# A change to a kernel

A Trainium2 kernel in raw Bass. Each change is traced through the code before it is run; then its result is given, and at the end why.

## The inputs

The reference program's inputs, by name, type and shape:

~~~text
x: float32 [1, 2048, 256]
ctx_768: float32 [1, 1601, 192]
mask_BxS2_bf1: bool [1, 1601]
L0_xattn_g_norm: float32 [256]
L0_xattn_null_kv: float32 [2, 64]
L0_xattn_Wq: float32 [256, 1024]
L0_xattn_Wkv: float32 [192, 2048]
L0_xattn_Wout: float32 [1024, 256]
L0_xattn_g_out: float32 [256]
L0_ffn_k0: bool [512, 1024]
L0_ffn_k1: bool [1024, 1024]
L0_ffn_k2: bool [1024, 256]
L0_ffn_s0: float32 []
L0_ffn_s1: float32 []
L0_ffn_s2: float32 []
~~~

## The kernel

This version passes the check below. Parts that the changes do not touch are left out, as marked.

~~~python
from contextlib import ExitStack
import concourse.bass as bass
from concourse import mybir
F32 = mybir.dt.float32
F32R = mybir.dt.float32r
U8 = mybir.dt.uint8
ALU = mybir.AluOpType
ACT = mybir.ActivationFunctionType
AX = mybir.AxisListType
P = 128
SEQ, DIM = 2048, 256
CTX, CDIM = 1601, 192
HEADS, HD = 16, 64
INNER = HEADS * HD
PAIRS = HEADS // 2
QT = SEQ // P
QB, QW = 4, 512
DC = DIM // P
KEYS = CTX + 1
KT = (KEYS + P - 1) // P
KPAD = KT * P
NULL_TILE, NULL_ROW = CTX // P, CTX % P
CAUG = CDIM + 2
C1 = CAUG - P
KCH = KPAD // 4
# ... lines 26 to 28 left out
MXJ = 4 * MXF + 1
QH = QT // 2
SW = QW // 2
FF = 1024
FK = FF // P
EPS = 1e-5
SCALE = float(HD) ** -0.5
# ... lines 36 to 40 left out
BY_VECTOR = {QB * PAIRS - 1: (5, 6, 7, 8)}
BY_TENSOR = {b: (12,) for b in range(QB * PAIRS - QB, QB * PAIRS - 1)} | {QB * PAIRS - 1: (11, 12)}
assert STEPS % 2 == 0 and (STEPS - RING // 2) % RING == 0
# ... lines 44 to 50 stand in the diff
REST_AT = {0: 9, 1: 12, 2: 9, 3: 8}
W1_AT = {17: (0, 1, 2), 18: (3, 4, 5), 21: (6,), 22: (7,)}
W0_AT = {17: (0, 1), 18: (2, 3)}
ONE_SUM = QB * PAIRS - 2
ALL_BY_VECTOR = CYCLES * (PAIRS - 1) + 18
def maxima_jobs(dn, qb, plain=False):
    at = MXJ - 1 if plain else REST_AT[qb]
    order = list(range(at)) + [MXJ - 1] + list(range(at, MXJ - 1))
    return [(dn, qb, i, k) for k, i in enumerate(order)]
def plan_pair(first, last):
    plan = [{"pre": [], "post": [], "C": [], "spare": []} for _ in range(CYCLES)]
# ... lines 62 to 78 left out
    for c in range(CYCLES):
        jobs = []
        if not last:
            jobs += [("K", 1, i) for i in range(4) if K_AT[i] == c] + [("Q", 1, i) for i in range(4) if Q_AT[i] == c]
# ... lines 83 to 87 left out
        for job in jobs:
            assert c not in (0, 7, 13, 20)
            plan[c]["spare"].append((y, job))
            y += 1
        if last and c in C_AT:
            assert x >= len(stream)
# ... lines 94 to 98 left out
PLAN_LAST, X_LAST, Y_LAST, _ = plan_pair(False, True)
assert X_FIRST == X_PAIR and THIRD_FIRST == THIRD_PAIR
def plan_head():
# ... lines 102 to 108 stand in the diff
        order += queries(c)
    for job in maxima_jobs(0, 0, True):
        order += [("SA",) + job, next(values)]
    for job in maxima_jobs(0, 1)[:HEAD_SA]:
        order += [("SA",) + job, next(values)]
        if job[3] == 0:
            order += [("MX", 0)]
# ... lines 116 to 122 stand in the diff
            x += 1
        else:
            out.append((y, job))
# ... lines 126 to 135 left out
def sums_of(b):
    return [kt for kt in range(KT) if kt not in BY_VECTOR.get(b, ()) + BY_TENSOR.get(b, ())]
def adds_of(b):
    tiles = sums_of(b)
    if b >= ONE_SUM:
        return [(0, tiles[0:2])] + [(0, (kt,)) for kt in tiles[2:]]
    chains = [(0, tiles[0:2]), (1, tiles[2:4])] + [(i % 2, (kt,)) for i, kt in enumerate(tiles[4:])]
# ... lines 143 to 145 left out
def freed_by(b, kt):
    return sums_until(b) + next(k for k, (_, tiles) in enumerate(adds_of(b)) if kt in tiles) + 1
def sums_job(plan, dn, qb):
    return next(y for at in plan for y, job in at["spare"] if job == ("L", dn, qb))
def seeds_until(step):
    k, odd = divmod(step, 2)
    if k < ALL_BY_VECTOR:
        return k + 1, 2 * k + 1 + odd
# ... lines 154 to 166 left out
def rows(g):
    return slice(HD * g, HD * g + HD)
def quarter(q):
    return slice(32 * q, 32 * q + 32)
def xattn_ffn_kernel(nc, x, ctx_in, mask, g_norm, null_kv, wq, wkv, wout, g_out, k0, k1, k2, s0, s1, s2, out):
    v_dram = nc.dram_tensor("v_scratch", [PAIRS, P, KT, P], F32, kind="Internal").ap()
# ... lines 173 to 176 left out
    with ExitStack() as es:
        def psum(name, shape):
            return es.enter_context(nc.psum_tensor(name, shape, F32))
        def sem(name):
            return es.enter_context(nc.semaphore(name))
        start = (nc.sbuf_base + 63) // 64 * 64
        at = {"": start}
        def sb(name, shape, dt=F32, region=""):
            size = 1
            for n in shape[1:]:
                size *= n
            size = (size * (1 if dt == U8 else 4) + 63) // 64 * 64
            t = nc.alloc_sbuf_tensor_at(name, shape, dt, offset=at[region])
            at[region] += size
            return t
# ... lines 192 to 212 left out
        wkp1 = [sb(f"wkp1_{u}", [C1, P]) for u in range(2)]
        qh, ql, kh, kl = [], [], [], []
        def operands(u):
            qh.append(sb(f"qh{u}", [P, SEQ], F32R))
            ql.append(sb(f"ql{u}", [P, SEQ], F32R))
            kh.append(sb(f"kh{u}", [P, KPAD], F32R))
            kl.append(sb(f"kl{u}", [P, KPAD], F32R))
# ... lines 220 to 223 left out
        cT0 = sb("cT0", [P, KPAD])
        cT1 = sb("cT1", [C1, KPAD])
        end_tail0 = at["tail1"] = at["head"] = at[""]
# ... lines 227 to 231 left out
        at["vp0"] = at[""]
        vp = [sb("vp0", [P, KT, P]), vp1]
        acc = [sb(f"acc{r}", [P, 2, QW]) for r in range(2)]
# ... lines 235 to 241 stand in the diff
        xs = sb("xs", [P, QT, DIM], region="head")
        mask8 = sb("mask8", [KT, P], U8, region="head")
        maskf = sb("maskf", [KT, P], region="head")
        grow = sb("grow", [DC, P], region="head")
        m13 = sb("m13", [P, KT], region="head")
        st = sb("st", [P, QT, 6], region="head")
        mv = sb("mv", [P, QT, 2], region="head")
        sd = sb("sd", [P, QT], region="head")
        rs = sb("rs", [P, QT], region="head")
        assert at["head"] <= end_head
        k0raw = sb("k0raw", [P, 2 * DC, FF], U8, region="spent")
        k1raw = sb("k1raw", [P, FK, FF], U8, region="spent")
        k2raw = sb("k2raw", [P, FK, DIM], U8, region="spent")
        gout = sb("gout", [P, DIM], region="spent")
        wo_sb = sb("wo_sb", [P, PAIRS, DIM], region="spent")
        at["sum"] = at["spent"]
        hf = [sb(f"hf{r}", [P, QW], region="spent") for r in range(2)]
        assert at["spent"] <= end_tail0, (at["spent"], end_tail0)
        xres = sb("xres", [P, QT, DIM], region="tail0")
        w0 = sb("w0", [P, DC, FF], F32R, region="tail0")
        w1 = [sb("w1_0", [P, FF], F32R, region="tail0")]
# ... lines 263 to 266 left out
        assert at["tail0"] <= end_spent, (at["tail0"], end_spent)
        at["late"] = end_all
        attn = [sb(f"attn{r}", [P, DIM], region="spent") for r in range(2)]
        assert at["spent"] <= end_tail0, (at["spent"], end_tail0)
        at["odd"] = end_all + (FK - 2) * FF * 4
        w1 += [sb(f"w1_{k}", [P, FF], F32R, region="late") for k in range(1, FK)]
# ... lines 273 to 278 stand in the diff
        ylo = sb("ylo", [P, DC, QW], F32R, region="tail1")
        h0hi = sb("h0hi", [P, FK, QW], F32R, region="tail1")
        assert at["tail1"] <= end_early
        h0lo = sb("h0lo", [P, FK, QW], F32R, region="tail1")
        assert at["tail1"] <= end_early + 3 * 2 * QW * 4
# ... lines 284 to 286 left out
        assert at["tail1"] <= end_all, (at["tail1"], end_all)
# ... lines 288 to 301 left out
        ps_v = [ps_s[1][:, g, :] for g in range(2)]
        ps_t = ps_o
        ps_f = [ps_x[:, 0, :], ps_x[:, 1, :], ps_s[1][:, 0, :]]
# ... lines 305 to 312 stand in the diff
        null_set = sem("null_set")
        maskf_made, maskT_made, m13_made, keybias_made = sem("maskf_made"), sem("maskT_made"), sem("m13_made"), sem("keybias_made")
        flag_made = sem("flag_made")
        ctx_masked = sem("ctx_masked")
        tr_made, tr_free = sem("tr_made"), sem("tr_free")
        vh_made, vh_free = sem("vh_made"), sem("vh_free")
        v_stored = [sem(f"v_stored{r}") for r in range(2)]
# ... lines 320 to 380 left out
        def pair_loop(eng, body):
            body(FIRST_PAIR, PLAN_FIRST, True, False)
            for n in range(1, PAIRS - 1):
# ... lines 384 to 389 left out
        def load_pair_weights(eng, n, u):
            c = n * P
            eng.dma_start(wqp[:, :, :], wq[:, bass.ds(c, P)].rearrange("(c p) n -> p c n", p=P)).then_inc(w_loaded[u], 16)
            eng.dma_start(wkp0[u][:, :], wkv[0:P, bass.ds(c, P)]).then_inc(w_loaded[u], 16)
            eng.dma_start(wkp1[u][0:CDIM - P, :], wkv[P:CDIM, bass.ds(c, P)]).then_inc(w_loaded[u], 16)
        @block.sync
        def _(sp):
            half = NULL_TILE // 2
            for h in range(2):
                tiles = slice(h * half, (h + 1) * half)
                sp.dma_start(ctxA[:, tiles, 0:CDIM], ctx_in[0, h * half * P:(h + 1) * half * P, :].rearrange("(t p) c -> p t c", p=P)).then_inc(ld_ctx[h], 16)
            sp.wait_ge(clear_ctx, 2)
            sp.dma_start(mask8[0:NULL_TILE, :], mask[0, 0:NULL_TILE * P].rearrange("(t p) -> t p", p=P)).then_inc(ld_mask, 16)
            sp.dma_start(mask8[NULL_TILE:KT, 0:NULL_ROW], mask[:, NULL_TILE * P:CTX]).then_inc(ld_mask, 16)
            sp.dma_start(ctxA[0:NULL_ROW, NULL_TILE, 0:CDIM], ctx_in[0, NULL_TILE * P:CTX, :]).then_inc(ld_ctx[2], 16)
# ... lines 405 to 408 left out
            sp.wait_ge(init, 4)
            row = CDIM - P
            for u in range(2):
                sp.dma_start(wkp1[u][row:row + 1, :].rearrange("a (h d) -> a h d", h=2),
# ... lines 413 to 430 stand in the diff
                sp.dma_start(m_dram[n, qb].rearrange("g (t w) -> (g t) w", w=P), rowbuf[qb % 2][:, :]).then_inc(shift_stored, 16)
            def spread_shift(n, qb):
                b = blocks(n, qb)
# ... lines 434 to 438 left out
                sp.dma_start(shift[qb % 2][:, :, :], m_dram[n, qb].unsqueeze(0).broadcast_to([P, 2, QW])).then_inc(shift_set[qb], 16)
# ... lines 440 to 442 left out
            def store_sums(n, qb):
                b = blocks(n, qb)
                sp.wait_ge(s_copied, b + 1)
                for g in range(2):
                    sp.dma_start(s_dram[n, qb, g].rearrange("(h w) -> h w", w=SW), s_sb[g * HD:g * HD + HD:32, :]).then_inc(s_stored, 16)
# ... lines 448 to 455 left out
            def spread_rec(n, qb):
                b = blocks(n, qb)
                sp.wait_ge(r_stored, 16 * (b + 1))
                for g in range(2):
                    sp.dma_start(rb[rows(g), :], r_dram[n, qb, g, :].unsqueeze(0).broadcast_to([HD, QW])).then_inc(r_loaded, 16)
# ... lines 461 to 466 stand in the diff
                    store_v(job[1] // 2)
                    stores += 1
                    if stores == 1:
                        spread_shift(0, 0)
                elif job[0] == "MX":
                    store_shift(0, 0)
# ... lines 473 to 478 stand in the diff
            def body(pair, plan, first, last):
                n, half, u = pair
                nn, nhalf, nu = after(pair)
# ... lines 482 to 488 left out
                if not last:
                    sp.dma_start(vp[nu][:, :, :], v_dram[nn]).then_inc(v_loaded[nu], 16)
# ... lines 491 to 504 left out
                if last:
                    sp.wait_ge(o_stored[0], 16 * (2 * PAIRS - 1))
# ... lines 507 to 513 left out
                if last:
                    sp.wait_ge(y0_var, 2)
                    sp.wait_ge(o_stored[1], 16 * (2 * PAIRS - 1))
# ... lines 517 to 536 left out
            for r in range(2):
                sp.wait_ge(o_stored[r], 16 * 2 * PAIRS)
# ... lines 539 to 547 left out
        def _(gp):
            gp.memset(ctxA[:, NULL_TILE, :], 0.0).then_inc(clear_ctx, 1)
# ... lines 550 to 552 left out
            gp.affine_select(out=ident[:, :], in_=ident[:, :], compare_op=ALU.not_equal, fill=1.0, base=0,
                             pattern=[[-1, P]], channel_multiplier=1).then_inc(ident_made, 1)
            gp.memset(ones[:, :], 1.0).then_inc(init, 1)
# ... lines 556 to 562 stand in the diff
            gp.memset(epscol[:, :], EPS)
            gp.memset(minus_one[:, :], -1.0)
            gp.memset(minus_half[:, :], -0.5)
            gp.memset(eps2col[:, :], EPS * EPS).then_inc(init, 1)
            gp.memset(ctxA[:, 0:NULL_TILE, CDIM + 1:CAUG], 0.0).then_inc(null_set, 1)
            gp.wait_ge(clear_ctx, 1)
            gp.affine_select(out=ctxA[:, NULL_TILE, CDIM + 1:CAUG], in_=ctxA[:, NULL_TILE, CDIM + 1:CAUG],
                             compare_op=ALU.not_equal, fill=1.0, base=-NULL_ROW, pattern=[[0, 1]],
                             channel_multiplier=1).then_inc(null_set, 1)
            gp.memset(mx[:, :, :], 0.0).then_inc(init, 1)
            def add(n, u, qb, k):
# ... lines 574 to 576 left out
                terms = [prob[:, slot(u, KT * qb + kt), :, :] for kt in tiles]
# ... lines 578 to 617 left out
            gp.sem_inc(sums_p, 1)
            gp.wait_ge(init, 6)
            pair_loop(gp, body)
            def root(i, r, n):
                gp.wait_ge(cv_made, n + 1)
                gp.tensor_tensor(cve[i % 2][:, r:r + 1], cmv[i % 2][:, r, 1:2], epscol[:, :], ALU.add).then_inc(cve_made, 1)
                gp.wait_ge(cve_made, n + 1)
                gp.tensor_tensor(crs[i % 2][:, r:r + 1], cve[i % 2][:, r:r + 1], minus_half[:, 0:1], ALU.pow).then_inc(crs_made, 1)
# ... lines 626 to 634 left out
        def _(act):
            act.sem_inc(p_made, S_BUFS)
            act.sem_inc(f_free, 3)
            def spare(c, j, job, pair):
                at = y_count(j, pair)
                ps = y_bank(c, j, pair)
                if job[0] in "KQ":
                    nxt, _, nu = after(pair)
                    act.wait_ge(y_job_made, at + 1)
                    if job[0] == "K":
                        cols = slice(job[2] * KCH, (job[2] + 1) * KCH)
                        act.activation(kh[nu][:, cols], ps[:, 0:KCH], ACT.Copy).then_inc(k_hi, 1)
                    else:
                        cols = slice(job[2] * QW, (job[2] + 1) * QW)
                        act.activation(qh[nu][:, cols], ps[:, :], ACT.Copy).then_inc(q_hi, 1)
                elif job[0] == "MX":
                    _, dn, qb = job
# ... lines 652 to 656 left out
                    act.activation(rowbuf[qb % 2][:, :], ps[0:8, 0:P], ACT.Copy, scale=-1.0).then_inc(row_made, 1)
                    act.wait_ge(row_made, b + 1)
                    act.sem_inc(y_job_free, 1)
                else:
                    _, dn, qb = job
# ... lines 662 to 665 left out
                    act.activation(s_sb[:, :], ps[:, 0:SW], ACT.Copy).then_inc(s_copied, 1)
                    act.wait_ge(s_copied, b + 1)
                    act.sem_inc(y_job_free, 1)
            def copy_o(n, qb, first):
# ... lines 670 to 673 left out
                act.activation(o_sb[qb % 2][:, :], ps_o[qb % 2][:, :], ACT.Copy).then_inc(o_copied, 1)
            def evac_v(h):
                kt, half = h // 2, h % 2
                act.wait_ge(vh_made, h + 1)
                if half == 0 and kt >= 2:
                    act.wait_ge(v_stored[kt % 2], 16 * (kt // 2))
                act.activation(vsb[kt % 2][:, half * 512:(half + 1) * 512], ps_v[h % 2],
                               ACT.Copy).then_inc(vh_free, 1)
            roots = iter(range(4))
            def root():
                c = next(roots)
# ... lines 685 to 690 stand in the diff
                if job[0] == "CT":
                    i = job[1]
                    tiles = min(2, KT - 2 * i)
                    cols = slice(2 * i * P, (2 * i + tiles) * P)
                    act.wait_ge(tr_made, i + 1)
                    act.activation(cT0[:, cols], ps_tr[i % 2][:, 0:tiles * P], ACT.Copy)
# ... lines 697 to 702 stand in the diff
                    act.wait_ge(tr_made, i + 1)
                    for c in range(DC):
                        copied = act.activation(xT[:, c, t * P:(t + 2) * P], ps_tr[i % 2][:, c * 2 * P:(c + 1) * 2 * P],
                                                ACT.Copy, scale=gcol[:, c:c + 1])
                    copied.then_inc(tr_free, 1)
                elif job[0] == "V":
                    if job[2]:
                        evac_v(job[1])
                elif job[0] != "SA":
                    spare(0, n, ("MX", 0, 0) if job[0] == "MX" else (job[0], 0, job[1]), None)
                    if job in (("K", 1), ("K", 2)):
                        root()
                    if job == ("K", 3):
                        act.wait_ge(gcol_made, 1)
            def load_ffn_weights(i):
                if i == 0:
                    act.wait_ge(k_lo, 4 * PAIRS)
                    act.wait_ge(q_lo, QB * PAIRS)
                    act.dma_start(k1raw[:, :, :], k1.rearrange("(c p) n -> p c n", p=P)).then_inc(ld_raw, 16)
                elif i == 1:
                    act.dma_start(k0raw[:, :, :], k0.rearrange("(c p) n -> p c n", p=P)).then_inc(ld_raw, 16)
                elif i == 2:
                    act.dma_start(k2raw[:, :, :], k2.rearrange("(c p) n -> p c n", p=P)).then_inc(ld_raw, 16)
                elif i == 3:
                    act.dma_start(wo_sb[:, :, :], wout.rearrange("(c p) n -> p c n", p=P)).then_inc(ld_wo, 16)
                else:
                    act.dma_start(gout[:, :], g_out.unsqueeze(0).broadcast_to([P, DIM])).then_inc(ld_gout, 16)
            def last_sums():
                act.wait_ge(y_job_made, y_count(Y_LAST, LAST_PAIR) + 1)
                act.wait_ge(s_stored, 32 * (QB * PAIRS - 1))
                act.activation(s_sb[:, :], ps_last[:, 0:SW], ACT.Copy).then_inc(s_copied, 1)
# ... lines 734 to 738 left out
            def seed(n, c):
                if CYCLES * n + c >= ALL_BY_VECTOR:
                    return
                for s in (2 * c, 2 * c + 1):
                    qb, kt = s // KT, s % KT
                    if kt < 2:
# ... lines 745 to 752 left out
                    act.activation(ps_s[s % S_BUFS][:, heads, :], shift[qb % 2][:, heads, :], ACT.Copy).then_inc(seeded_a, 1)
            def body(pair, plan, first, last):
# ... lines 755 to 757 left out
                for c in range(CYCLES):
                    for s in (2 * c, 2 * c + 1):
                        kt = s % KT
# ... lines 761 to 770 left out
                        act.activation(prob[:, slot(u, s), :, :], ps_s[s % S_BUFS][:, :, :], ACT.Exp,
                                       bias=keybias[:, kt:kt + 1], scale=SCALE).then_inc(p_made, 1)
# ... lines 773 to 776 left out
                    if c == K_AT[0] and first:
                        for r in range(2):
                            act.wait_ge(v_stored[r], 16 * ((KT + 1 - r) // 2))
# ... lines 780 to 799 left out
                if last:
                    for h in range(2):
                        act.wait_ge(t_made, 2 * h + 2)
                        act.activation(yhi[:, :, 2 * h * P:(2 * h + 2) * P], ps_x[:, h, :].rearrange("p (c q) -> p c q", c=DC),
                                       ACT.Copy).then_inc(yhi_made, 2)
# ... lines 805 to 809 left out
            def round_y(b, t):
                act.wait_ge(t_made, turns_before(b) + t + 1)
                act.activation(yhi[:, :, t * P:(t + 1) * P], ps_t[t % 2][:, 0:DIM].rearrange("p (c q) -> p c q", c=DC),
                               ACT.Copy).then_inc(yhi_made, 1)
# ... lines 814 to 816 left out
            def relu(b, j, scale):
# ... lines 818 to 823 left out
                act.sem_inc(f_free, 1)
            def tail(b, with_next):
# ... lines 826 to 828 left out
                if start:
                    act.wait_ge(sums_p, sums_until(QB * PAIRS))
# ... lines 831 to 837 left out
                for m in range(DC):
                    j = 16 + m
                    act.wait_ge(f_made, 18 * b + j + 1)
                    act.activation(fT[m][:, :], ps_f[j % 3], ACT.Copy, scale=s2x8[:, :]).then_inc(fT_made, 1)
                    act.wait_ge(fT_made, DC * b + m + 1)
                    act.sem_inc(f_free, 1)
# ... lines 844 to 850 left out
        def _(dve):
            dve.sem_inc(c_free, 2)
            dve.sem_inc(out_stored[0], 16)
            dve.sem_inc(out_stored[1], 16)
            dve.sem_inc(t_free, 2)
            dve.sem_inc(h_free, 2)
# ... lines 857 to 862 left out
            dve.tensor_scalar(ctxA[:, :, CDIM], m13[:, :], -1.0, 1.0, ALU.mult, ALU.add).then_inc(flag_made, 1)
            dve.tensor_tensor(keybias[:, :], m13[:, :], ctxA[:, :, CDIM + 1], ALU.add).then_inc(keybias_made, 1)
# ... lines 865 to 868 left out
            for i in range(CT_N):
                if 2 * i == NULL_TILE:
                    dve.wait_ge(ld_ctx[2], 16)
                elif 2 * i % (NULL_TILE // 2) == 0:
                    dve.wait_ge(ld_ctx[4 * i // NULL_TILE], 16)
# ... lines 874 to 876 left out
            def statistics(c):
                dve.wait_ge(ld_x[c], 16)
                for t in range(4 * c, 4 * c + 4):
                    dve.bn_stats(st[:, t, :], xs[:, t, :]).then_inc(ln_stats, 1)
                dve.wait_ge(ln_stats, 4 * (c + 1))
                for t in range(4 * c, 4 * c + 4):
                    got = dve.bn_aggr(mv[:, t, :], st[:, t, :])
                got.then_inc(ln_var, 1)
            def normalise(c):
                dve.wait_ge(ln_sd, c + 1)
                dve.reciprocal(rs[:, 4 * c:4 * c + 4], sd[:, 4 * c:4 * c + 4]).then_inc(ln_rs, 1)
                dve.wait_ge(ln_rs, c + 1)
                dve.wait_ge(ln_var, c + 1)
                for t in range(4 * c, 4 * c + 4):
                    dve.tensor_scalar(xs[:, t, :], xs[:, t, :], mv[:, t, 0:1], rs[:, t:t + 1],
                                      ALU.subtract, ALU.mult).then_inc(ln_out, 1)
            def rest_of_keys(c, j, pair):
                nxt, _, nu = after(pair)
                cols = slice(c * KCH, (c + 1) * KCH)
                ps = y_bank(K_AT[c], j, pair)
                dve.wait_ge(k_hi, 4 * nxt + c + 1)
                dve.tensor_tensor(kl[nu][:, cols], ps[:, 0:KCH], kh[nu][:, cols].bitcast(F32), ALU.subtract).then_inc(k_lo, 1)
                dve.wait_ge(k_lo, 4 * nxt + c + 1)
                dve.sem_inc(y_job_free, 1)
            def rest_of_queries(c, j, pair):
                nxt, _, nu = after(pair)
                cols = slice(c * QW, (c + 1) * QW)
                ps = y_bank(Q_AT[c], j, pair)
                dve.wait_ge(q_hi, QB * nxt + c + 1)
                dve.tensor_tensor(ql[nu][:, cols], ps[:, :], qh[nu][:, cols].bitcast(F32), ALU.subtract).then_inc(q_lo, 1)
                dve.wait_ge(q_lo, QB * nxt + c + 1)
                dve.sem_inc(y_job_free, 1)
            def maxima(j, job, pair, ps, halves=None):
# ... lines 910 to 922 left out
                if k == MXJ - 1:
                    dve.wait_ge(x_free, at + 1)
                    if pair is None:
                        dve.wait_ge(init, 6)
# ... lines 927 to 933 left out
            def normalise_late(qb):
                b = blocks(PAIRS - 1, qb)
# ... lines 936 to 946 left out
            def statistics_of_block_0(i, j):
                at = x_count(j, LAST_PAIR)
                dve.wait_ge(x_made, at + 1)
                dve.wait_ge(pv_done, RING + STEPS * (PAIRS - 1))
# ... lines 951 to 954 left out
                    dve.tensor_copy(y0[:, t, :], ps_x[:, t % 2, 0:DIM]).then_inc(y0_step, 1)
                for t in range(2 * i, 2 * i + 2):
                    got = dve.bn_aggr(y0mv[0][:, t, :], y0st[:, t, :])
# ... lines 958 to 972 stand in the diff
                    maxima(j, job[1:], None, head_x(j))
            def attn_block_0(part):
                if part == 0:
# ... lines 976 to 978 left out
                    dve.tensor_tensor(y0[:, :, :], y0[:, :, :], gout[:, :].unsqueeze(1).broadcast_to([P, 4, DIM]), ALU.mult).then_inc(y0_step, 1)
                    return
                half = slice(2 * part - 2, 2 * part)
                dve.wait_ge(y0_step, 5)
                dve.tensor_tensor(xres[:, half, :], xres[:, half, :], y0[:, half, :], ALU.add).then_inc(y0_step, 1)
                dve.wait_ge(y0_step, 5 + part)
                for t in range(2 * part - 2, 2 * part):
                    dve.bn_stats(y0st[:, t, :], xres[:, t, :]).then_inc(y0_stats, 1)
                if part == 2:
# ... lines 988 to 991 left out
            def split_small_weights(q):
                if q == 0:
                    dve.wait_ge(ld_raw, 48)
                    dve.wait_ge(ld_g, 48)
                    dve.wait_ge(pv_done, RING + STEPS * (PAIRS - 1))
                    dve.tensor_scalar(s2x8[:, :], scol[:, 2:3], 8.0, None, ALU.mult).then_inc(s2_made, 1)
                cols = slice(q * DIM, (q + 1) * DIM)
                dve.tensor_tensor(w0[:, :, cols], k0raw[:, 0:DC, cols], k0raw[:, DC:2 * DC, cols], ALU.subtract).then_inc(w0_made, 1)
            def seed(n, c):
                alone = CYCLES * n + c >= ALL_BY_VECTOR
                for s in (2 * c, 2 * c + 1) if alone else (2 * c,):
                    qb, kt = s // KT, s % KT
# ... lines 1004 to 1041 left out
            def chain(b, k):
# ... lines 1043 to 1046 left out
                if k < 4:
# ... lines 1048 to 1050 left out
                    dve.sem_inc(stood, 1)
                    dve.bn_aggr(cmv[i % 2][:, 0, :], cst[i % 2][:, 0, :]).then_inc(cv_made, 1)
                if 1 <= k < 5:
                    i = k - 1
                    dve.wait_ge(crs_made, 8 * (b - 1) + ROOT[("A", i)] + 1)
                    dve.tensor_scalar(attn[i % 2][:, :], ps_c[i % 2][:, 0:DIM], cmv[i % 2][:, 0, 0:1], crs[i % 2][:, 0:1],
                                      ALU.subtract, ALU.mult).then_inc(c_free, 1)
# ... lines 1058 to 1061 left out
                    dve.sem_inc(stood, 1)
                    step(dve.bn_stats(cst[i % 2][:, 1, :], xr), ("B4", i))
                    dve.sem_inc(stood, 1)
                    dve.bn_aggr(cmv[i % 2][:, 1, :], cst[i % 2][:, 1, :]).then_inc(cv_made, 1)
                if 2 <= k < 6:
# ... lines 1067 to 1071 left out
                    dve.tensor_scalar(ysb[i % 2][:, :], xr, cmv[i % 2][:, 1, 0:1], crs[i % 2][:, 1:2],
                                      ALU.subtract, ALU.mult).then_inc(y_made, 1)
                if 4 <= k < 8:
                    rest_of_y(b, k - 4)
            def rest_of_y(b, t):
                dve.wait_ge(yhi_made, 4 * b + t + 1)
                dve.tensor_tensor(ylo[:, :, t * P:(t + 1) * P], ps_t[t % 2][:, 0:DIM].rearrange("p (c q) -> p c q", c=DC),
                                  yhi[:, :, t * P:(t + 1) * P].bitcast(F32), ALU.subtract).then_inc(y_split, 1)
                dve.wait_ge(y_split, 4 * b + t + 1)
                dve.sem_inc(t_free, 1)
            for h in range(2):
                dve.wait_ge(yhi_made, 2 * h + 2)
                dve.tensor_tensor(ylo[:, :, 2 * h * P:(2 * h + 2) * P], ps_x[:, h, :].rearrange("p (c q) -> p c q", c=DC),
                                  yhi[:, :, 2 * h * P:(2 * h + 2) * P].bitcast(F32), ALU.subtract).then_inc(y_split, 2)
            dve.wait_ge(y_split, 4)
            dve.sem_inc(t_free, 4)
            def split(b, j):
# ... lines 1089 to 1093 left out
                dve.tensor_tensor(lo[:, j % 8, :], hf[j % 2][:, :], hi[:, j % 8, :].bitcast(F32),
                                  ALU.subtract).then_inc(h_free, 1)
            def tail(b, with_next):
# ... lines 1097 to 1101 left out
                if start:
                    dve.wait_ge(sums_p, sums_until(QB * PAIRS))
# ... lines 1104 to 1114 left out
                for t in range(4):
# ... lines 1116 to 1120 left out
                    dve.sem_inc(t_free, 1)
# ... lines 1122 to 1131 left out
        def _(pe):
            pe.sem_inc(pv_done, RING)
# ... lines 1134 to 1137 left out
            pe.transpose(ps_o[1][:, 0:DC], grow[:, :], ident[0:DC, 0:DC]).then_inc(gT_made, 1)
            def project_v(h, part):
                kt, half = h // 2, h % 2
# ... lines 1141 to 1153 stand in the diff
                if k == 0:
                    pe.wait_ge(q_hi, QB * n + qb + 1)
                if k == 0 and qb == 0:
                    pe.wait_ge(k_hi, 4 * (n + 1))
                if i < MXJ - 1:
                    qt, chunk = 4 * qb + i // MXF, i % MXF
                    for g in range(2):
                        last = pe.matmul(ps[:, g, 0:MXW], qh[u][rows(g), qt * P:(qt + 1) * P],
                                         kh[u][rows(g), chunk * MXW:(chunk + 1) * MXW], start=True, stop=True)
                else:
                    for t in range(4):
                        for g in range(2):
                            last = pe.matmul(ps[:, g, t * MXR:(t + 1) * MXR], qh[u][rows(g), (4 * qb + t) * P:(4 * qb + t + 1) * P],
                                             kh[u][rows(g), MXF * MXW:KEYS], start=True, stop=True)
                last.then_inc(x_made, 1)
            def attn_out_0(i, j):
# ... lines 1170 to 1173 left out
                for t in range(2 * i, 2 * i + 2):
                    for k in range(PAIRS):
                        last = pe.matmul(ps_x[:, t % 2, 0:DIM], otb[:, k, t * P:(t + 1) * P], wo_sb[:, k, :],
                                         start=(k == 0), stop=(k == PAIRS - 1))
                last.then_inc(x_made, 1)
            def spare(c, j, job, pair, plan=None):
# ... lines 1180 to 1196 left out
                if job[0] == "K":
                    nxt, nhalf, nu = after(pair)
                    i = job[2]
                    if i == 0:
                        pe.wait_ge(w_loaded[nu], 48 * (nhalf + 1))
                        if pair is None:
                            pe.wait_ge(ld_null_k, 32)
                    cols = slice(i * KCH, (i + 1) * KCH)
# ... lines 1205 to 1209 left out
                elif job[0] == "Q":
                    i = job[2]
                    if pair is None:
                        pe.wait_ge(tr_free, CT_N + 2 * i + 2)
                    cols = slice(i * QW, (i + 1) * QW)
# ... lines 1215 to 1218 left out
                elif job[0] == "MX":
                    _, dn, qb = job
                    n = 0 if pair is None else pair[0] + dn
                    pe.wait_ge(mx_made, blocks(n, qb) + 1)
                    if pair is None:
                        pe.wait_ge(init, 6)
                    pe.matmul(ps[0:HD, 0:P], mx[:, qb % 2, :], ident[:, :], start=True, stop=True).then_inc(y_job_made, 1)
                else:
                    _, dn, qb = job
                    sums(ps, pair[0] + dn, qb)
            def sums(ps, n, qb):
                b = blocks(n, qb)
                terms = [prob[:, slot(n % 2, KT * qb + kt), :, :] for kt in BY_TENSOR.get(b, ())] + [acc[qb % 2]]
                for i, term in enumerate(terms):
                    if i == len(terms) - 1:
                        pe.wait_ge(sums_p, sums_until(b + 1))
                    for q in range(4):
                        cols = slice(q % 2 * SW, (q % 2 + 1) * SW)
                        last = pe.matmul(ps[quarter(q), 0:SW], ones[:, 0:32], term[:, q // 2, cols], start=(i == 0), stop=(i == len(terms) - 1))
                last.then_inc(y_job_made, 1)
            for n, job in HEAD:
                if job[0] == "CT":
# ... lines 1241 to 1244 left out
                    if i >= 2:
                        pe.wait_ge(tr_free, i - 1)
                    for k in range(min(2, KT - 2 * i)):
                        pe.transpose(ps_tr[i % 2][:, k * P:(k + 1) * P], ctxA[:, 2 * i + k, 0:P], ident[:, :])
                        last = pe.transpose(ps_tr[i % 2][0:C1, (2 + k) * P:(3 + k) * P], ctxA[:, 2 * i + k, P:CAUG], ident[:, :])
                    last.then_inc(tr_made, 1)
                    if i == CT_N - 1:
                        pe.wait_ge(tr_free, CT_N)
                elif job[0] == "XT":
                    t = 2 * job[1]
                    i = CT_N + job[1]
                    if t % 4 == 0:
                        pe.wait_ge(ln_out, t + 4)
                    pe.wait_ge(tr_free, i - 1)
                    for c in range(DC):
                        for k in range(2):
                            last = pe.transpose(ps_tr[i % 2][:, (2 * c + k) * P:(2 * c + k + 1) * P],
                                                xs[:, t + k, c * P:(c + 1) * P], ident[:, :])
# ... lines 1263 to 1268 stand in the diff
                    if n >= 2:
                        pe.wait_ge(x_free, n - 1)
                    maxima(n, job[1:], None, head_x(n))
# ... lines 1272 to 1274 left out
            pe.wait_ge(tr_free, CT_N + XT_N)
            def scores(n, u, s):
                qb, kt = s // KT, s % KT
                qs, ks = slice(qb * QW, (qb + 1) * QW), slice(kt * P, (kt + 1) * P)
# ... lines 1279 to 1281 left out
                for left, right in ((kh[u], qh[u]), (kl[u], qh[u]), (kh[u], ql[u])):
                    for g in range(2):
                        last = pe.matmul(ps_s[s % S_BUFS][:, g, :], left[rows(g), ks], right[rows(g), qs],
                                         start=False, stop=(right is ql[u]), skip_group_check=True)
                last.then_inc(s_made, 1)
            def values(n, u, s, plan, pair):
                qb, kt = s // KT, s % KT
                if kt == 0:
# ... lines 1290 to 1293 left out
                for g in range(2):
                    last = pe.matmul(ps_o[qb % 2][rows(g), :], vp[u][:, kt, rows(g)], prob[:, slot(u, s), g, :],
                                     start=(kt == 0), stop=(kt == KT - 1))
                last.then_inc(pv_done, 1)
            def last_sums(u):
# ... lines 1299 to 1302 left out
                for i, term in enumerate(terms):
                    for q in range(4):
                        cols = slice(q % 2 * SW, (q % 2 + 1) * SW)
# ... lines 1306 to 1395 left out
            def tail(b, with_next):
# ... lines 1397 to 1401 left out
                for m in range(8):
                    if start and m == 2:
                        pe.wait_ge(y_job_free, y_count(Y_LAST, LAST_PAIR))
                        pe.wait_ge(o_copied, QB * PAIRS)
# ... lines 1406 to 1443 left out
~~~

## The check

Each version is built for the chip and then run in the instruction-level simulator with its race detector on. The run must end, and the outputs must be finite and agree with the reference within bounds. A version can fail by a data race, a semaphore race, a deadlock, NaN or inf, wrong values, a read of memory that it has not written, or a refusal by the build. The simulator fills memory that was never written with NaN and refuses most reads of bytes that still belong to an earlier tile.

## Change 1, to the kernel above

~~~diff
--- before.py
+++ after.py
@@ -44,7 +44,9 @@
 assert MXF == 3 and 0 < MXR and MXR % 2 == 0 and 4 * MXR <= 512 and KPAD % 4 == 0
 CT_N = (KT + 1) // 2
 XT_N = QT // 2
-V_BESIDE_K = [0, 2, 2, 3]
+V_FIRST = 17
+V_CUT = 6 * P
+PARTS = {0: [("T1", 0), ("T3", 0)], 1: [("W", 0)], 2: [("W", 1)], 3: [("T1", 1), ("T3", 1)]}
 K_AT, Q_AT, MX_AT, L_AT, C_AT = (4, 5, 6, 10), (11, 14, 18, 19), (21, 3, 8, 16), (9, 15, 22, 2), (17, 18)
 RECIP_AT = (11, 17, 24, 4)
 HEAD_SA = 10
@@ -102,7 +104,8 @@
     values = iter([("V", h, part) for h in range(2 * KT) for part in range(2)])
     order = [("CT", i) for i in range(CT_N)]
     for c in range(4):
-        order += [("K", c)] + [next(values) for _ in range(V_BESIDE_K[c])]
+        order += [("P",) + part for part in PARTS[c]] + [("K", c)]
+    order += [next(values) for _ in range(V_FIRST)]
     def queries(c):
         return [("XT", 2 * c), next(values), ("XT", 2 * c + 1), next(values), ("Q", c), next(values)]
     for c in range(4):
@@ -116,7 +119,7 @@
     order += [job for job in values]
     out, x, y = [], 0, 0
     for job in order:
-        if job[0] in ("CT", "XT", "V"):
+        if job[0] in ("CT", "XT", "V", "P"):
             out.append((None, job))
         elif job[0] == "SA":
             out.append((x, job))
@@ -235,7 +238,7 @@
         end_all = at[""]
         assert end_all <= nc.sbuf_usable_end, end_all
         wv0 = sb("wv0", [P, INNER], region="head")
-        wv1 = sb("wv1", [C1, INNER], region="head")
+        wv1 = sb("wv1", [P, INNER], region="head")
         vsb = [sb(f"vsb{r}", [P, INNER], region="head") for r in range(2)]
         ctxA = sb("ctxA", [P, KT, CAUG], region="head")
         assert at["head"] <= end_early
@@ -273,6 +276,13 @@
         otb = sb("otb", [P, PAIRS, QW], region="late")
         acc_d = sb("acc_d", [P, 2, QW], region="sum")
         fT = [sb(f"fT{m}", [P, QW], region="shift") for m in range(DC)]
+        at["parts"] = end_all
+        chi0, clo0, c1 = [sb(name, [P, KPAD], F32R, region="parts") for name in ("chi0", "clo0", "c1")]
+        assert at["parts"] <= at["odd"]
+        at["parts"] = at["odd"] + FF * 4
+        whi = [sb(f"whi{r}", [P, INNER], F32R, region="parts") for r in range(2)]
+        wlo = [sb(f"wlo{r}", [P, INNER], F32R, region="parts") for r in range(2)]
+        assert at["parts"] <= at["late"]
         acc_odd = sb("acc_odd", [P, 2, QW], region="odd")
         assert at["late"] <= nc.sbuf_usable_end, (at["late"], nc.sbuf_usable_end)
         yhi = sb("yhi", [P, DC, QW], F32R, region="tail1")
@@ -305,8 +315,9 @@
         ps_last = ps_s[1][:, 1, :]
         ld_ctx = [sem(f"ld_ctx{c}") for c in range(3)]
         ld_mask, ld_x, ld_g = sem("ld_mask"), [sem(f"ld_x{c}") for c in range(4)], sem("ld_g")
-        ld_wv, ld_null_k, ld_null_v = sem("ld_wv"), sem("ld_null_k"), sem("ld_null_v")
+        ld_wv, ld_null_k = sem("ld_wv"), sem("ld_null_k")
         init = sem("init")
+        v_hi, v_lo, v_null, v_rest = sem("v_hi"), sem("v_lo"), sem("v_null"), sem("v_rest")
         ld_gn, gT_made, gcol_made = sem("ld_gn"), sem("gT_made"), sem("gcol_made")
         ident_made = sem("ident_made")
         clear_ctx = sem("clear_ctx")
@@ -413,18 +424,21 @@
                              null_kv[0:1, :].unsqueeze(1).broadcast_to([1, 2, HD])).then_inc(ld_null_k, 16)
             load_pair_weights(sp, 0, 0)
             load_x(1)
-            sp.dma_start(wv1[row + 1:row + 2, :].rearrange("a (h d) -> a h d", h=HEADS),
-                         null_kv[1:2, :].unsqueeze(1).broadcast_to([1, HEADS, HD])).then_inc(ld_null_v, 16)
             sp.dma_start(wv0[:, :], wkv[0:P, INNER:2 * INNER]).then_inc(ld_wv, 16)
-            sp.dma_start(wv1[0:CDIM - P, :], wkv[P:CDIM, INNER:2 * INNER]).then_inc(ld_wv, 16)
+            for r in range(2):
+                sp.dma_start(wv1[rows(r), :], wkv[P:CDIM, INNER:2 * INNER]).then_inc(ld_wv, 16)
             load_x(2)
             load_x(3)
             for c, s in enumerate((s0, s1, s2)):
                 sp.dma_start(scol[:, c:c + 1], s.unsqueeze(0).broadcast_to([P, 1])).then_inc(ld_g, 16)
             def store_v(kt):
                 sp.wait_ge(vh_free, 2 * (kt + 1))
-                sp.dma_start(v_dram[:, :, kt, :].rearrange("r p d -> p r d"),
-                             vsb[kt % 2][:, :].rearrange("p (r d) -> p r d", d=P)).then_inc(v_stored[kt % 2], 16)
+                keys = slice(0, NULL_ROW if kt == NULL_TILE else P)
+                sp.dma_start(v_dram[:, keys, kt, :].rearrange("r p d -> p r d"),
+                             vsb[kt % 2][keys, :].rearrange("p (r d) -> p r d", d=P)).then_inc(v_stored[kt % 2], 16)
+                if kt == NULL_TILE:
+                    sp.dma_start(v_dram[:, NULL_ROW + 1:P, kt, :].rearrange("r p d -> p r d"),
+                                 vsb[kt % 2][NULL_ROW + 1:P, :].rearrange("p (r d) -> p r d", d=P)).then_inc(v_rest, 16)
             def store_shift(n, qb):
                 b = blocks(n, qb)
                 sp.wait_ge(row_made, b + 1)
@@ -461,6 +475,9 @@
             def store_o(n, qb):
                 sp.wait_ge(norm_done, blocks(n, qb) + 1)
                 sp.dma_start(o_dram[n, :, qb * QW:(qb + 1) * QW], o_sb[qb % 2][:, :]).then_inc(o_stored[qb % 2], 16)
+            for g in range(2):
+                sp.dma_start(v_dram[:, NULL_ROW, NULL_TILE, rows(g)],
+                             null_kv[1:2, :].broadcast_to([PAIRS, HD])).then_inc(v_null, 16)
             stores = 1
             for _, job in HEAD:
                 if job[0] == "V" and job[1] % 2 and job[2]:
@@ -473,6 +490,8 @@
                     stores = 0
             for r in range(2):
                 sp.wait_ge(v_stored[r], 16 * ((KT + 1 - r) // 2))
+            sp.wait_ge(v_rest, 16)
+            sp.wait_ge(v_null, 32)
             sp.dma_start(vp[0][:, :, :], v_dram[0]).then_inc(v_loaded[0], 16)
             def load_ot(b):
                 sp.dma_start(otb[:, :, :], o_dram[:, :, bass.ds(b * QW, QW)].rearrange("k p q -> p k q")).then_inc(ot_loaded, 16)
@@ -556,7 +575,7 @@
             gp.wait_ge(init, 1)
             gp.wait_ge(ident_made, 2)
             gp.wait_ge(clear_ctx, 2)
-            gp.memset(wv1[CDIM - P:C1, :], 0.0).then_inc(init, 1)
+            gp.sem_inc(init, 1)
             for u in range(2):
                 gp.memset(wkp1[u][CDIM - P:C1, :], 0.0).then_inc(init, 1)
             gp.wait_ge(init, 4)
@@ -685,6 +704,16 @@
                 act.wait_ge(ln_var, c + 1)
                 act.activation(sd[:, 4 * c:4 * c + 4], mv[:, 4 * c:4 * c + 4, 1], ACT.Sqrt, scale=1.0 + EPS,
                                bias=eps2col[:, :]).then_inc(ln_sd, 1)
+            def high_part(what, r):
+                cols = slice(V_CUT, KPAD) if r else slice(0, V_CUT)
+                if what == "W":
+                    act.wait_ge(ld_wv, 48)
+                    act.activation(whi[r][:, :], (wv1 if r else wv0)[:, :], ACT.Copy).then_inc(v_hi, 1)
+                elif what == "T1":
+                    act.wait_ge(tr_free, CT_N)
+                    act.activation(chi0[:, cols], cT0[:, cols], ACT.Copy).then_inc(v_hi, 1)
+                else:
+                    act.activation(c1[rows(0), cols], cT1[rows(0), cols], ACT.Copy).then_inc(v_hi, 1)
             act.wait_ge(init, 5)
             act.activation(preload[:, 0:1], epscol[:, :], ACT.Sqrt)
             for n, job in HEAD:
@@ -697,6 +726,8 @@
                     act.activation(cT1[:, cols], ps_tr[i % 2][0:C1, 2 * P:(2 + tiles) * P], ACT.Copy).then_inc(tr_free, 1)
                     if i >= CT_N - 2:
                         root()
+                elif job[0] == "P":
+                    high_part(*job[1:])
                 elif job[0] == "XT":
                     t = 2 * job[1]
                     i = CT_N + job[1]
@@ -958,15 +989,29 @@
                 got.then_inc(y0_var, 1)
                 dve.wait_ge(y0_step, 2 * i + 2)
                 dve.sem_inc(x_free, 1)
+            low_parts = iter(range(1, 7))
+            def low_part(what, r):
+                dve.wait_ge(v_hi, next(low_parts))
+                cols = slice(V_CUT, KPAD) if r else slice(0, V_CUT)
+                if what == "W":
+                    dve.tensor_tensor(wlo[r][:, :], (wv1 if r else wv0)[:, :], whi[r][:, :].bitcast(F32), ALU.subtract).then_inc(v_lo, 1)
+                elif what == "T1":
+                    dve.tensor_tensor(clo0[:, cols], cT0[:, cols], chi0[:, cols].bitcast(F32), ALU.subtract).then_inc(v_lo, 1)
+                else:
+                    dve.tensor_tensor(c1[rows(1), cols], cT1[rows(0), cols], c1[rows(0), cols].bitcast(F32), ALU.subtract).then_inc(v_lo, 1)
             statistics(0)
             statistics(1)
             normalise(0)
-            normalise(1)
-            beside_k = {0: lambda: statistics(2), 1: lambda: statistics(3), 2: lambda: normalise(2), 3: lambda: normalise(3)}
             for j, job in HEAD:
                 if job[0] == "K":
                     rest_of_keys(job[1], j, None)
-                    beside_k[job[1]]()
+                    if job[1] == 3:
+                        for c in (1, 2, 3):
+                            if c > 1:
+                                statistics(c)
+                            normalise(c)
+                elif job[0] == "P":
+                    low_part(*job[1:])
                 elif job[0] == "Q":
                     rest_of_queries(job[1], j, None)
                 elif job[0] == "SA":
@@ -1141,13 +1186,17 @@
                 keys, cols = slice(kt * P, (kt + 1) * P), slice(half * 512, (half + 1) * 512)
                 if part == 0:
                     if h == 0:
-                        pe.wait_ge(ld_wv, 32)
-                        pe.wait_ge(ld_null_v, 16)
+                        pe.wait_ge(v_lo, 4)
+                    if h == 2 * (V_CUT // P):
+                        pe.wait_ge(v_lo, 6)
                     if h >= 2:
                         pe.wait_ge(vh_free, h - 1)
-                    pe.matmul(ps_v[h % 2], cT0[:, keys], wv0[:, cols], start=True, stop=False)
+                    pe.matmul(ps_v[h % 2], chi0[:, keys], whi[0][:, cols], start=True, stop=False)
+                    pe.matmul(ps_v[h % 2], clo0[:, keys], whi[0][:, cols], start=False, stop=False)
+                    pe.matmul(ps_v[h % 2], chi0[:, keys], wlo[0][:, cols], start=False, stop=False)
                 else:
-                    pe.matmul(ps_v[h % 2], cT1[:, keys], wv1[:, cols], start=False, stop=True).then_inc(vh_made, 1)
+                    pe.matmul(ps_v[h % 2], c1[:, keys], whi[1][:, cols], start=False, stop=False)
+                    pe.matmul(ps_v[h % 2], c1[:, keys], wlo[1][:, cols], start=False, stop=True).then_inc(vh_made, 1)
             def maxima(j, job, pair, ps):
                 dn, qb, i, k = job
                 n, _, u = pair if pair is not None and dn == 0 else after(pair)
@@ -1263,6 +1312,8 @@
                     last.then_inc(tr_made, 1)
                 elif job[0] == "V":
                     project_v(*job[1:])
+                elif job[0] == "P":
+                    continue
                 elif job[0] == "SA":
                     if n == 1:
                         pe.wait_ge(tr_free, CT_N + XT_N)
~~~

### Trace

1. The hunks, in order.
   - Constants: `V_BESIDE_K` goes; `V_FIRST = 17`, `V_CUT = 768` and `PARTS` come.
   - `plan_head`: `("P", ...)` jobs stand before each `("K", c)`, 17 values follow K3, and "P" takes no x or y number.
   - `wv1` grows from `[C1, INNER]` to `[P, INNER]`.
   - New region "parts": `chi0`, `clo0`, `c1`, `whi`, `wlo`.
   - Semaphores: `ld_null_v` goes; `v_hi`, `v_lo`, `v_null`, `v_rest` come.
   - SP loads: `wv1` is loaded twice by `rows(r)`, so `ld_wv` reaches 48.
   - `store_v` splits tile 12 around row `NULL_ROW`; two DMAs write the null row; two waits stand before the `vp[0]` load.
   - GpSimd: the `wv1` memset becomes `sem_inc(init, 1)`.
   - ACT: `high_part` and its job branch.
   - DVE: `low_part`; `normalise(1)`, `statistics(2)`, `statistics(3)` and `normalise(2)` move behind K3.
   - PE: five fp32r matmuls in `project_v`; "P" is skipped.

2. Head counts. KT = 13, CT_N = 7, MXJ = 13 and values number 2·26 = 52. The new order takes 17 + 4·3 + 13 + 10 = 52, so `next(values)` never runs dry and the closing list is empty. `("MX", 0)` follows value index 42; the store for index 43 (h = 21, part 1, kt = 10) follows it in SP, and there `stores` becomes 1 for `spread_shift(0, 0)`. That ordering holds.

3. Space for "parts". `chi0`, `clo0` and `c1` take 3·1664·4 = 19968 bytes, below `at["odd"]` = end_all + 24576. The four weight tiles start at end_all + 28672 and take 4·4096 = 16384, ending at end_all + 45056. Late holds seven `w1` tiles (28672) plus `otb` (8·512·4 = 16384), also 45056. The assertion `at["parts"] <= at["late"]` holds by equality. The `acc_odd` range of 4096 bytes is skipped.

4. Arithmetic of V. `c1` rows 0 to 63 are the high part of `cT1`, rows 64 to 127 the low part; `wv1` holds the same weights on both halves. Then `c1` by `whi[1]` gives (hi + lo)·Whi, and by `wlo[1]` gives (hi + lo)·Wlo. Are all 128 rows of `c1` written? `c1[rows(0)]` by ACT and `c1[rows(1)]` by DVE, over columns 0:768 and 768:1664. Yes. Both SBUF inputs of that DVE subtraction start at partition 0, so the quadrant rule in the Trainium skill's VectorE page does not bite.

5. Null row. `NULL_ROW` = 1601 − 1536 = 65. Tile 12 stores rows 0 to 64 and 66 to 127, and the two null DMAs write row 65 for each half of 64 columns. SP waits `v_rest` 16 and `v_null` 32 before reading `v_dram[0]`. The bytes are covered and disjoint. Removing the `wv1` memset leaves `init`'s count intact, and the DMAs now write every row of `wv1`.

6. `v_hi` and `v_lo` counts. The ACT order is T1/0, T3/0, W/0, W/1, T1/1, T3/1: six increments. DVE waits 1 to 6 in the same order. PE waits `v_lo` 4 at h = 0 and 6 at h = 12 (kt = 6, column 768). The numbers match. T1 waits `tr_free` 7 for `cT0` and `cT1`, while W waits the full `ld_wv` of 48.

7. Moved blocks on DVE: who waits for what they signalled? `statistics(c)` ends in `got.then_inc(ln_var, 1)`. DVE now runs `statistics(0)`, `statistics(1)`, `normalise(0)`, leaving `ln_var` = 2. The third and fourth increments come only inside `if job[1] == 3:`, after `rest_of_keys(3, ...)`.
   The reader on another engine is ACT's `root()`: `c = next(roots)`, then `act.wait_ge(ln_var, c + 1)`. It is called at `if i >= CT_N - 2`, so CT jobs 5 and 6 take c = 0 and 1 and wait for 1 and 2. Both pass. The next call stands under `if job in (("K", 1), ("K", 2))`, which the diff leaves alone. At K1, c = 2 and the wait is `ln_var >= 3`.

8. ACT by hand from there. P T1/0 makes `v_hi` 1, T3/0 makes 2, K0 makes `k_hi` 1, P W/0 makes `v_hi` 3, K1 makes `k_hi` 2, then `root()` waits for `ln_var` 3. Nothing later on ACT issues: P W/1, K2, the second-half parts and K3 stand behind it.
   DVE by hand: `low_part` takes `v_hi` 1 and 2, `rest_of_keys(0)` takes `k_hi` 1, `low_part("W", 0)` takes `v_hi` 3, `rest_of_keys(1)` takes `k_hi` 2, then `low_part("W", 1)` waits for `v_hi` 4.
   That fourth increment is ACT's W/1 copy, behind the blocked root. Even past it, `rest_of_keys(3)` needs `k_hi` 4 before `statistics(2)`.

9. Could anything else free the cycle? In the earlier code, `beside_k[0]` ran `statistics(2)` just after K0, so `ln_var` reached 3 without needing ACT's K1 to finish; `beside_k[1]` served c = 3 likewise. The diff removes that table and adds no increment of `ln_var`. The `roots` iterator still yields 0, 1, 2, 3 and both ACT call sites are unchanged. Some ACT and DVE setup lines are left out, but they are untouched by the diff. The cycle stays closed: ACT waits for DVE's third `ln_var`, and DVE waits for ACT's fourth `v_hi`.

10. Is it met before another fault? The layout asserts hold, and the new operands are fp32r tiles written by ACT or DVE and consumed by PE in SBUF. No unordered access appears among the jobs before K1. PE can go on with K2 and K3 only while banks are free, and it needs `v_lo` 4 for h = 0, of which DVE gives 3. The stop does not depend on timing: it happens on every schedule. The forecast is a hang in the head, at ACT's `root()` after K1 and DVE's `low_part("W", 1)`.

Verdict before the run: it deadlocks (chance of passing: 3 in 100).

### Result

The version deadlocked.

~~~text
DeadlockException: Deadlock detected!
simulate(): machine quiescent with 50 timeline(s) still parked — deadlock:
  core 0 I-196: parked on SemWait { wait: SyncWait { sync_type: semaphore, id: 131, ant_name: Some("vh_free"), wait_mode: sem_ge_imm, wait_value: Some(2), wait_reg: None }, receive_overhead_ns: 0 }
  core 0 I-2241: parked on SemWait { wait: SyncWait { sync_type: semaphore, id: 135, ant_name: Some("ln_var"), wait_mode: sem_ge_imm, wait_value: Some(3), wait_reg: None }, receive_overhead_ns: 8 }
  core 0 I-5924: parked on SemWait { wait: SyncWait { sync_type: semaphore, id: 112, ant_name: Some("v_hi"), wait_mode: sem_ge_imm, wait_value: Some(4), wait_reg: None }, receive_overhead_ns: 7 }
[cut]
~~~

## Trying a fix

Steps 7 to 9 found this fault: `ln_var` >= 3 is ACT's third `root()`, `v_hi` >= 4 is DVE's `low_part("W", 1)`; `vh_free` >= 2 is SP's `store_v(0)`, downstream. The list is cut. Both roots must follow K3. Separately, ACT's guard on `vsb` omits `v_rest`, which likely leaves a race.

~~~diff
--- before.py
+++ after.py
@@ -742,7 +742,7 @@
                 elif job[0] != "SA":
                     spare(0, n, ("MX", 0, 0) if job[0] == "MX" else (job[0], 0, job[1]), None)
-                    if job in (("K", 1), ("K", 2)):
+                    if job == ("K", 3):
                         root()
-                    if job == ("K", 3):
+                        root()
                         act.wait_ge(gcol_made, 1)
             def load_ffn_weights(i):
@@ -809,4 +809,5 @@
                         for r in range(2):
                             act.wait_ge(v_stored[r], 16 * ((KT + 1 - r) // 2))
+                        act.wait_ge(v_rest, 16)
                     if c == 0 and not first:
                         copy_o(n - 1, QB - 1, False)
~~~

ACT issues all six high parts and K3 before waiting for `ln_var` 3 and 4. DVE then passes `rest_of_keys(3)`, and its later normalises need only those two roots. The root count remains four. The added `v_rest` wait needs the same tile-12 copies as `v_stored[0]`, so it closes no cycle. The remaining risk is a fault past the head that the deadlock hid, perhaps in the new overlapping region, whose later writers are partly unprinted. Chance of passing: 76 in 100.

The patched version passed the check.

The run confirms that the patched version ends and passes; it was not run on a chip. Moving both `root()` calls behind K3 cures the deadlock. It gives up evacuating V on ACT while `statistics(2)` and `statistics(3)` run. "Both roots must follow K3" holds only while DVE's order stays: `statistics(2)` and `statistics(3)` could instead go back beside K0 and K1. The later normalises do not "need only those two roots": `normalise(1)` waits for `ln_sd` 2, from a CT root. The `v_rest` hunk rests on a guess at left-out lines and was not run alone, so its need is unproven.

## Why change 1 failed

The rule comes from the code: each engine's queue runs in order, so two waits deadlock when each stands ahead of the signal that the other needs. Before the change, `beside_k[0]` ran `statistics(2)` right after K0's remainder, and `beside_k[1]` ran `statistics(3)` after K1's, each ahead of the root that reads it. A chip would hang too.

The trace in hindsight. Steps 7 and 8 decided it and hold. Step 9 correctly named `beside_k[0]` as the earlier protection. Step 9 set the left-out ACT and DVE setup lines aside as untouched by the diff, which alone does not show that they add no `ln_var`; the message confirms that they add none. The trace named no second fault. The runs do not settle whether it missed one at `v_rest`, because the failing run stopped early and the patched one had the added wait. The failing run stopped before V was projected, so it does not settle steps 4 and 5 in full; the patched version keeps those lines and passed.

To carry over. When a producer's block is moved later on one engine's queue, list every wait on its semaphore in the other engines' job order, including ones reached through an iterator such as `roots`, and check that no wait that now stands ahead of the block, new or old, needs work queued behind those waits, directly or through another engine's queue.
